# A change to a kernel

A Trainium2 kernel in Tile for eight cores. Each change is traced through the code before it is run; then its result is given, and at the end why.

## The inputs

From the reference program:

~~~python
kernel_name = 'mk_adaln_d1_jaxref_r4_e1bc7a'
_drawn_inputs = setup_float32
def setup_float32(seed: int=0):
    np.random.seed(seed)
    _w = jnp.asarray
    def _L0_attn_setup():
        import jax, jax.numpy as jnp
        import numpy as np
        B, S, HID = (4, 256, 256)
        H, D = (16, 64)
        NEG_INF = -10000000000.0
        def rope_alternate(inputs, position, min_timescale=1.0, max_timescale=10000.0):
            d = inputs.shape[-1]
            half = d // 2
            fraction = 2.0 * jnp.arange(half, dtype=jnp.float32) / d
            timescale = min_timescale * (max_timescale / min_timescale) ** fraction
            sinusoid = position[:, :, None, None] / timescale
            sin, cos = (jnp.sin(sinusoid), jnp.cos(sinusoid))
            first, second = jnp.split(inputs, 2, axis=-1)
            return jnp.concatenate([(first * cos - second * sin).astype(inputs.dtype), (second * cos + first * sin).astype(inputs.dtype)], axis=-1)
        key = jax.random.key(0)
        k1, k2, k3 = jax.random.split(key, 3)
        x = jax.random.normal(k1, (B, S, HID), dtype=jnp.float32)
        wqkv = jax.random.normal(k2, (HID, 3 * H * D), dtype=jnp.float32) * (1.0 / np.sqrt(HID))
        wo = jax.random.normal(k3, (H * D, HID), dtype=jnp.float32) * (1.0 / np.sqrt(H * D))
        return {'x': x, 'wqkv': wqkv, 'wo': wo}
    _L0_attn_in = _L0_attn_setup()
    def _L0_ffn_setup():
        import jax, jax.numpy as jnp
        import numpy as np
        NUM_EXPERTS = 8
        HIDDEN = 256
        FFN = 1024
        BATCH = 2
        SEQ = 512
        key = jax.random.key(0)
        k_x, k_g, k_u, k_d = jax.random.split(key, 4)
        scale_in = 1.0 / np.sqrt(HIDDEN)
        scale_mid = 1.0 / np.sqrt(FFN)
        return {'hidden_states': jax.random.normal(k_x, (BATCH, SEQ, HIDDEN), dtype=jnp.float32), 'Wg': jax.random.normal(k_g, (NUM_EXPERTS, HIDDEN, FFN), dtype=jnp.float32) * scale_in, 'Wu': jax.random.normal(k_u, (NUM_EXPERTS, HIDDEN, FFN), dtype=jnp.float32) * scale_in, 'Wd': jax.random.normal(k_d, (NUM_EXPERTS, FFN, HIDDEN), dtype=jnp.float32) * scale_mid}
    _L0_ffn_in = _L0_ffn_setup()
    _L0_c = _w((lambda *s: np.random.randn(*s).astype(np.float32) * 0.05)(8, 256))
    _L0_wmod = _w((lambda *s: np.random.randn(*s).astype(np.float32) * 0.05)(256, 6 * 256) * 256 ** (-0.5))
    _d = {'L0_attn_x': _L0_attn_in['x'], 'L0_attn_wqkv': _L0_attn_in['wqkv'], 'L0_attn_wo': _L0_attn_in['wo'], 'L0_ffn_Wg': _L0_ffn_in['Wg'], 'L0_ffn_Wu': _L0_ffn_in['Wu'], 'L0_ffn_Wd': _L0_ffn_in['Wd'], 'L0_c': _L0_c, 'L0_wmod': _L0_wmod}
    _x0 = _d['L0_attn_x']
    _d['L0_attn_x'] = jax.random.normal(jax.random.fold_in(jax.random.key(0), 1), (8, 512, 256), dtype=_x0.dtype)
    del _x0
    return _d
def setup_float32(seed=0):
    import zlib
    import numpy as np
    out = dict(_drawn_inputs(seed))
    spreads = {}
    factors = {}
    for name, (base, spread) in spreads.items():
        noise = np.random.default_rng([zlib.crc32(name.encode()), seed]).standard_normal(out[name].shape)
        drawn = base * np.exp(spread * noise) if base else spread * noise
        out[name] = jnp.asarray(drawn.astype(out[name].dtype))
    for name, factor in factors.items():
        out[name] = (out[name] * factor).astype(out[name].dtype)
    return out
def setup_inputs():
    return {k: jnp.asarray(v).astype(jnp.bfloat16) for k, v in setup_float32(0).items()}
~~~

## The kernel

This version passes the check below.

~~~python
import contextlib
import numpy as np
import ml_dtypes
import concourse.bass as bass
import concourse.tile as tile
from concourse import mybir
BF16 = mybir.dt.bfloat16
F32 = mybir.dt.float32
ALU = mybir.AluOpType
ACTF = mybir.ActivationFunctionType
P = 128
S = 512
NB = 4
HID = 256
KC = 2
H = 16
D = 64
FQ = H * D
E = 8
FFN = 1024
FT = FFN // P
EPS = 1e-5
def input_shard_spec():
    b = ("core_a", "core_b", "hbm")
    return {"L0_attn_x": (b, None, None), "L0_c": (b, None)}
def _rope_tables():
    half = D // 2
    fraction = 2.0 * np.arange(half, dtype=np.float64) / D
    timescale = 10000.0**fraction
    ang = np.arange(S, dtype=np.float64)[None, :] / timescale[:, None]
    cos, sin = np.cos(ang), np.sin(ang)
    ct = np.concatenate([cos] * 4, axis=0)
    st = np.concatenate([sin] * 4, axis=0)
    t = np.stack([ct, st, -st], axis=1).reshape(P, 3, 2, S // 2)
    return np.ascontiguousarray(t.transpose(0, 2, 1, 3)).reshape(P, 3 * S).astype(ml_dtypes.bfloat16)
class DstSplit:
    def __init__(self, parts):
        self.parts = parts
    def __getitem__(self, key):
        p, k, cols = key
        n = S // len(self.parts)
        a = cols.start // n
        return self.parts[a][p, k, cols.start - a * n : cols.stop - a * n]
def kernel(tc, ins, outs):
    nc = tc.nc
    x_d, wqkv_d, wo_d = ins["L0_attn_x"], ins["L0_attn_wqkv"], ins["L0_attn_wo"]
    wg_d, wu_d, wd_d = ins["L0_ffn_Wg"], ins["L0_ffn_Wu"], ins["L0_ffn_Wd"]
    c_d, wmod_d = ins["L0_c"], ins["L0_wmod"]
    out = outs[0]
    rope_d = nc.inline_tensor(_rope_tables(), name="rope_tables")
    with contextlib.ExitStack() as stack:
        stack.enter_context(tc.manual_schedule())
        cp = stack.enter_context(tc.sbuf_pool(name="const", bufs=1))
        ps = stack.enter_context(tc.psum_pool(name="ps", bufs=1))
        def bank(tag, shape, dtype, bufs=1):
            return ps.tile(shape, dtype, name=tag, tag=tag, bufs=bufs)
        x_sb = cp.tile([P, NB, HID], BF16, name="x_sb")
        c_sb = cp.tile([P, KC], BF16, name="c_sb")
        wmod_sb = cp.tile([P, KC, 6 * HID], BF16, name="wmod_sb", tag="W6")
        wqkv_sb = cp.tile([P, KC, 3 * FQ], BF16, name="wqkv_sb", tag="W12")
        rope_sb = cp.tile([P, 2, 3, S // 2], BF16, name="rope_sb")
        wo_sb = cp.tile([P, FT, HID], BF16, name="wo_sb")
        def load_x(eng, hb):
            eng.dma_start(out=x_sb[:, 2 * hb : 2 * hb + 2], in_=x_d[0, hb * 256 : (hb + 1) * 256].rearrange("(i p) d -> p i d", p=P))
        def load_wmod(eng, lo, hi):
            eng.dma_start(out=wmod_sb[:, :, lo:hi], in_=wmod_d[:, lo:hi].rearrange("(k p) f -> p k f", p=P))
        def load_wqkv(eng, lo, hi):
            eng.dma_start(out=wqkv_sb[:, :, lo:hi], in_=wqkv_d[:, lo:hi].rearrange("(k p) f -> p k f", p=P))
        def load_rope(a):
            nc.sync.dma_start(out=rope_sb[:, a], in_=rope_d[:, a * 3 * S // 2 : (a + 1) * 3 * S // 2].rearrange("p (t s) -> p t s", t=3))
        load_x(nc.sync, 0)
        nc.scalar.dma_start(out=c_sb[:], in_=c_d[0].rearrange("(k p) -> p k", p=P))
        load_wmod(nc.sync, 0, 512)
        load_wqkv(nc.sync, FQ, FQ + S)
        load_wqkv(nc.sync, 0, S)
        load_rope(0)
        load_wqkv(nc.sync, FQ + S, 2 * FQ)
        load_wqkv(nc.sync, S, FQ)
        load_x(nc.sync, 1)
        load_wqkv(nc.sync, 2 * FQ, 3 * FQ)
        load_wmod(nc.sync, 512, 1536)
        load_rope(1)
        nc.sync.dma_start(out=wo_sb[:], in_=wo_d.rearrange("(k p) f -> p k f", p=P))
        wg_sb = [cp.tile([P, KC, FFN], BF16, name=f"wg{e}") for e in range(E)]
        wu_sb = [cp.tile([P, KC, FFN], BF16, name=f"wu{e}") for e in range(E)]
        wd_sb = [cp.tile([P, FT, HID], BF16, name=f"wd{e}") for e in range(E)]
        def load_expert(e, what):
            dst, src = ((wg_sb, wg_d), (wu_sb, wu_d), (wd_sb, wd_d))[what]
            nc.sync.dma_start(out=dst[e][:], in_=src[e].rearrange("(k p) f -> p k f", p=P))
        for what in range(3):
            load_expert(0, what)
        wsrc = cp.tile([P, S], BF16, name="wsrc", tag="M1")
        keep = lambda n=1: warm_up(n, None)
        nc.vector.memset(wsrc[:], 0.0)
        ident = cp.tile([P, P], BF16, name="ident")
        nc.gpsimd.memset(ident[:], 0.0)
        nc.gpsimd.affine_select(out=ident[:], in_=ident[:], compare_op=ALU.not_equal, fill=1.0, base=0, pattern=[[-1, P]], channel_multiplier=1)
        mask = cp.tile([P, S], BF16, name="mask")
        nc.gpsimd.memset(mask[:], 0.0)
        nc.gpsimd.affine_select(out=mask[:, S - P : S], in_=mask[:, S - P : S], compare_op=ALU.is_ge, fill=-8e10, base=0, pattern=[[-1, P]], channel_multiplier=1)
        mhalf = cp.tile([P, NB], F32, name="mhalf")
        nc.gpsimd.memset(mhalf[:], -0.5)
        wk = stack.enter_context(tc.sbuf_pool(name="work", bufs=2))
        st = cp.tile([P, NB, 6], F32, name="st")
        mv = cp.tile([P, 2, NB, 2], F32, name="mv")
        rs = cp.tile([P, 2, NB], F32, name="rs")
        def layer_norm_T(src, blocks, dstT, which):
            layer_norm_stats(src, blocks, which)
            layer_norm_apply(src, blocks, dstT, which)
        def layer_norm_stats(src, blocks, which):
            b0, b1 = blocks[0], blocks[-1] + 1
            for b in blocks:
                sb = wk.tile([P, 6], F32, name="bst", tag="bst")
                nc.vector.bn_stats(sb[:], src[:, b, :])
                nc.vector.bn_aggr(mv[:, which, b, :], sb[:])
            nc.vector.tensor_scalar(rs[:, which, b0:b1], in0=mv[:, which, b0:b1, 1], scalar1=EPS, scalar2=None, op0=ALU.add)
            nc.gpsimd.tensor_tensor(rs[:, which, b0:b1], in0=rs[:, which, b0:b1], in1=mhalf[:, b0:b1], op=ALU.pow)
        def layer_norm_xn(src, b, which):
            xn = wk.tile([P, HID], BF16, name="xn")
            nc.vector.tensor_scalar(xn[:], in0=src[:, b, :], scalar1=mv[:, which, b, 0:1], scalar2=rs[:, which, b : b + 1], op0=ALU.subtract, op1=ALU.mult)
            return xn
        def layer_norm_tr(xn, tag="mx"):
            tp = bank(tag, [P, KC, P], BF16, 2 if tag in "gu" else 1)
            for k in range(KC):
                nc.tensor.transpose(tp[:, k, :], xn[:, k * P : (k + 1) * P], ident[:])
            return tp
        def layer_norm_x(src, b, which, tag="mx"):
            return layer_norm_tr(layer_norm_xn(src, b, which), tag)
        def layer_norm_affine(tp, b, dstT, which, on_dve=False, split=False):
            for k in range(KC):
                if on_dve or (split and k == 1):
                    nc.vector.tensor_scalar(dstT[:, k, b * P : (b + 1) * P], in0=tp[:, k, :], scalar1=modT[which][:, 2 + k : 3 + k], scalar2=modT[which][:, k : k + 1], op0=ALU.mult, op1=ALU.add)
                    continue
                nc.scalar.activation(dstT[:, k, b * P : (b + 1) * P], tp[:, k, :], ACTF.Identity, scale=modT[which][:, 2 + k : 3 + k], bias=modT[which][:, k : k + 1])
        def layer_norm_apply(src, blocks, dstT, which, tag="mx"):
            for b in blocks:
                layer_norm_affine(layer_norm_x(src, b, which, tag), b, dstT, which)
        HS = S // 2
        qT = [cp.tile([P, H // 4, 2, HS], BF16, name=f"qT{a}") for a in range(2)]
        kT = [cp.tile([P, H // 4, 2, HS], BF16, name=f"kT{a}") for a in range(2)]
        v_sb = [cp.tile([P, H, D + 1], BF16, name=f"v{b}", tag=f"v{b}") for b in range(NB)]
        for b in range(NB):
            nc.gpsimd.memset(v_sb[b][:, :, D : D + 1], 1.0)
        hT = [cp.tile([P, KC, HS], BF16, name=f"hT{a}") for a in range(2)]
        h2T = [cp.tile([P, KC, P], BF16, name=f"h2T{b}") for b in range(NB)]
        x1 = [cp.tile([P, HID], F32, name=f"x1{b}") for b in range(NB)]
        def qk_unit(a, which, tg, dve_add=False, tag="g"):
            dst, base = ((kT[a], FQ), (qT[a], 0))[which]
            A = bank(tag, [P, 2, HS], F32, 2)
            for s_ in range(2):
                c0 = base + (2 * tg + s_) * P
                for k in range(KC):
                    nc.tensor.matmul(A[:, s_, :], lhsT=wperm[:, k, c0 : c0 + P], rhs=hT[a][:, k, :], start=(k == 0), stop=(k == KC - 1))
            a_sb = wk.tile([P, 2, HS], BF16, name="a_sb", tag="hh", bufs=4)
            def evac():
                nc.scalar.copy(a_sb[:], A[:])
            def rope():
                t1 = wk.tile([P, 2, HS], BF16, name="t1", tag="s")
                t2 = wk.tile([P, 2, HS], BF16, name="t2", tag="u_sb")
                nc.vector.tensor_tensor(t1[:], in0=a_sb[:], in1=rope_sb[:, a, 0, :].unsqueeze(1).to_broadcast([P, 2, HS]), op=ALU.mult)
                nc.vector.tensor_tensor(t2[:], in0=a_sb[:], in1=rope_sb[:, a, 1:3, :], op=ALU.mult)
                (nc.vector if dve_add else nc.gpsimd).tensor_tensor(dst[:, tg, :, :], in0=t1[:], in1=t2[:, ::-1, :], op=ALU.add)
            return evac, rope
        def v_unit(b, hh, later=False, tag="g"):
            a = b // 2
            vp = bank(tag, [P, S], F32, 2)
            for k in range(KC):
                nc.tensor.matmul(vp[:], lhsT=hT[a][:, k, (b % 2) * P : (b % 2 + 1) * P], rhs=wqkv_sb[:, k, 2 * FQ + hh * S : 2 * FQ + (hh + 1) * S], start=(k == 0), stop=(k == KC - 1))
            def evac(eng=nc.scalar.copy):
                eng(v_sb[b][:, hh * 8 : (hh + 1) * 8, :D], vp[:].rearrange("p (h d) -> p h d", d=D))
            if later:
                return evac
            evac()
        GH = 4
        class Attn:
            def __init__(self, i, wide, late=99):
                self.i, self.W = i, (i + 1) * P
                self.wide, self.late = wide, late
                self.nmax = wk.tile([P, H], F32, name="nmax")
                self.rc = wk.tile([P, H], F32, name="rc")
                self.cx = wk.tile([P, H, D], BF16, name="cx", bufs=1)
                self.lgs, self.mls, self.pTs, self.cps, self.ctps = {}, {}, {}, {}, {}
            def mx(self, shape, dtype):
                return bank("acc" if self.wide and shape[1] == GH else "mx", shape, dtype)
            def lg(self, p):
                i, W = self.i, self.W
                if i == 0 and p in (1, 3):
                    banks = [bank(t, [P, S], F32) for t in ("mx", "acc")]
                elif self.wide and p % 2 and p < self.late:
                    banks = [bank("u", [P, S], F32, 2) for _ in range(2)]
                else:
                    banks = [bank(f"lg{o}", [P, S], F32) for o in range(2)]
                tg, j0 = p // 2, (p % 2) * 2
                for half in range((i + 2) // 2):
                    c0, c1 = half * HS, min(W, (half + 1) * HS)
                    for s_ in range(2):
                        for o in range(2):
                            r0 = (j0 + o) * 32
                            nc.tensor.matmul(banks[o][:, c0:c1], lhsT=qT[i // 2][r0 : r0 + 32, tg, s_, (i % 2) * P : (i % 2 + 1) * P], rhs=kT[half][r0 : r0 + 32, tg, s_, : c1 - c0], start=(s_ == 0), stop=(s_ == 1), tile_position=(r0, 0))
                self.lgs[p] = banks
            def ttr(self, p):
                W = self.W
                if self.wide:
                    pair = wk.tile([P, 2, HS], F32, name="mlp", tag="ml")
                    tiles = [pair[:, o, :] for o in range(2)]
                else:
                    tiles = [wk.tile([P, S], F32, name="ml", tag="ml") for o in range(2)]
                for o, lg in enumerate(self.lgs.pop(p)):
                    h = 2 * p + o
                    nc.vector.tensor_tensor_reduce(out=tiles[o][:, :W], in0=lg[:, :W], in1=mask[:, S - W : S], scale=-0.125, scalar=3.0e38, op0=ALU.add, op1=ALU.min, accum_out=self.nmax[:, h : h + 1])
                    self.mls[h] = tiles[o]
            def ex(self, p):
                i, W = self.i, self.W
                if p % 2 == 0:
                    self.pr = wk.tile([P, GH, W], BF16, name="pr", tag="pr")
                for o in range(2):
                    h = 2 * p + o
                    nc.scalar.activation(self.pr[:, h % GH, :], self.mls.pop(h)[:, :W], ACTF.Exp, scale=-1.0, bias=self.nmax[:, h : h + 1])
                if p % 2:
                    pT = wk.tile([P, GH * (i + 1), P], BF16, name="pT", tag="t" if self.i == 0 and p % 4 == 1 else "pT")
                    nc.sync.dma_start_transpose(pT[:], self.pr[:].rearrange("p g w -> p (g w)"))
                    next_load(self, p)
                    self.pTs[p // 2] = pT
            def pv(self, g, tag=None):
                i, pT = self.i, self.pTs.pop(g)
                cps = bank(tag, [P, GH, D + 1], F32) if tag else self.mx([P, GH, D + 1], F32)
                for j in range(GH):
                    h = g * GH + j
                    for kb in range(i + 1):
                        nc.tensor.matmul(cps[:, j, :], lhsT=pT[:, j * (i + 1) + kb, :], rhs=v_sb[kb][:, h, :], start=(kb == 0), stop=(kb == i))
                self.cps[g] = cps
            def cxn(self, g):
                cps = self.cps.pop(g)
                sl = slice(g * GH, (g + 1) * GH)
                nc.vector.reciprocal(self.rc[:, sl], cps[:, :, D])
                nc.vector.tensor_tensor(self.cx[:, sl, :], in0=cps[:, :, :D], in1=self.rc[:, sl].unsqueeze(2).to_broadcast([P, GH, D]), op=ALU.mult)
            def ctp(self, g):
                cxf = self.cx[:].rearrange("p h d -> p (h d)")
                ctp = self.mx([P, 2, P], BF16)
                if g == 0:
                    self.cxT = wk.tile([P, FT, P], BF16, name="cxT", bufs=1)
                for k in range(2):
                    nc.tensor.transpose(ctp[:, k, :], cxf[:, (2 * g + k) * P : (2 * g + k + 1) * P], ident[:])
                self.ctps[g] = ctp
            def cte(self, g):
                nc.scalar.copy(self.cxT[:, 2 * g : 2 * g + 2], self.ctps.pop(g)[:])
            def wo(self, lo=0, hi=FT):
                if lo == 0:
                    self.wop = bank("u", [P, HID], F32, 2) if self.wide else bank("mx", [P, HID], F32)
                for k in range(lo, hi):
                    nc.tensor.matmul(self.wop[:], lhsT=self.cxT[:, k, :], rhs=wo_sb[:, k, :], start=(k == 0), stop=(k == FT - 1))
            def res(self):
                i, wop = self.i, self.wop
                nc.vector.tensor_tensor(x1[i][:], in0=wop[:], in1=x_sb[:, i, :], op=ALU.add)
                layer_norm_stats(X1(), [i], 1)
        class X1:
            def __getitem__(self, key):
                return x1[key[1]][:, :]
        LAG = 2
        class Ffn:
            def __init__(self, units):
                self.units = units
                self.hh, self.acc = {}, {}
                self.seen = {}
            def up(self, n):
                blk, e, f = self.units[n]
                g = bank("g", [P, 4, P], F32, 2)
                u = bank("u", [P, 4, P], F32, 2)
                for dstp, w in ((g, wg_sb[e]), (u, wu_sb[e])):
                    for j in range(4):
                        for k in range(KC):
                            nc.tensor.matmul(dstp[:, j, :], lhsT=w[:, k, (f + j) * P : (f + j + 1) * P], rhs=h2T[blk][:, k, :], start=(k == 0), stop=(k == KC - 1))
                self.g, self.u = g, u
                self.t = wk.tile([P, 4, P], F32, name="t")
                nc.scalar.activation(self.t[:], g[:], ACTF.Tanh, scale=0.5)
            def gate(self, n, pool_h):
                s = wk.tile([P, 4, P], BF16, name="s")
                hh = wk.tile([P, 4, P], BF16, name="hh", bufs=4)
                if pool_h:
                    u_sb = wk.tile([P, 4, P], BF16, name="u_sb")
                    nc.scalar.copy(u_sb[:], self.u[:])
                nc.vector.scalar_tensor_tensor(s[:], in0=self.t[:], scalar=1.0, in1=self.g[:], op0=ALU.add, op1=ALU.mult)
                if pool_h:
                    nc.gpsimd.tensor_tensor(hh[:], in0=s[:], in1=u_sb[:], op=ALU.mult)
                else:
                    nc.vector.tensor_tensor(hh[:], in0=s[:], in1=self.u[:], op=ALU.mult)
                self.hh[n] = hh
            def down(self, n):
                if n < 0:
                    return
                blk, e, f = self.units[n]
                hh = self.hh.pop(n)
                a = blk // 2
                first = a not in self.acc
                if first:
                    self.acc[a] = bank(("acc", "lg0")[a], [P, 2, HID], F32)
                self.seen[blk] = self.seen.get(blk, 0) + 1
                for j in range(4):
                    nc.tensor.matmul(self.acc[a][:, blk % 2, :], lhsT=hh[:, j, :], rhs=wd_sb[e][:, f + j, :], start=(first and j == 0), stop=(self.seen[blk] == 2 * E and j == 3), skip_group_check=True)
        mines = {}
        def finish_blocks(acc, blocks, tag, last=False):
            nb = len(blocks)
            a = blocks[0] // 2
            if a not in mines:
                mines[a] = cp.tile([P, 2, HID], BF16, name=f"mine{a}", tag=f"M{a}")
            c0 = blocks[0] % 2
            mine = mines[a][:, c0 : c0 + nb, :]
            for b in blocks:
                tmp = wk.tile([P, HID], F32, name="tmp2", tag="tmp", bufs=1)
                nc.vector.tensor_tensor(tmp[:], in0=acc[:, b % 2, :], in1=gates[:, 1, :], op=ALU.mult)
                nc.vector.tensor_tensor(mines[a][:, b % 2, :], in0=tmp[:], in1=x1[b][:], op=ALU.add)
            every = cp.tile([P, 8, nb * HID], BF16, name=f"every{blocks[0]}", tag=tag)
            with tc.collective(replica_groups=[list(range(8))], shared_outs=[every[:]], sems=1) as cc:
                (recv,) = cc.sems
                inc = cc.remote_dma_broadcast_einops(every[:], mine.rearrange("p b d -> p (b d)"), remote_sem=recv, repeat="R p f -> S p R f")
                cc.wait_inc(recv, inc, acquire=[every[:]])
            r0 = blocks[0] * P
            for q in range(2):
                for b in range(nb):
                    (nc.scalar if last and q else nc.sync).dma_start(out=out[q * 4 : q * 4 + 4, r0 + b * P : r0 + (b + 1) * P].rearrange("r p d -> p r d"), in_=every[:, q * 4 : q * 4 + 4, b * HID : (b + 1) * HID])
        warm = bank("acc", [P, S], F32)
        def warm_up(n, warm=warm):
            warm = warm or bank("g", [P, S], F32, 2)
            for _ in range(n):
                nc.tensor.matmul(warm[:], lhsT=wsrc[:, :P], rhs=wsrc[:], start=True, stop=True)
        warm_up(8)
        layer_norm_stats(x_sb, [0, 1], 0)
        sc = cp.tile([P, KC], BF16, name="sc")
        scb = cp.tile([P, 2, KC, P], BF16, name="scb", tag="M0")
        modT = [cp.tile([P, 4], F32, name=f"modT{j}") for j in range(2)]
        gates = cp.tile([P, 2, HID], F32, name="gates")
        if True:
            th = wk.tile([P, KC], F32, name="th", bufs=1)
            nc.scalar.activation(th[:], c_sb[:], ACTF.Tanh, scale=0.5)
            tw = wk.tile([P, KC], F32, name="tw", bufs=1)
            nc.vector.scalar_tensor_tensor(tw[:], in0=th[:], scalar=1.0, in1=c_sb[:], op0=ALU.add, op1=ALU.mult)
            nc.vector.tensor_scalar(sc[:], in0=tw[:], scalar1=0.5, scalar2=None, op0=ALU.mult)
            lo = wk.tile([P, KC], F32, name="lo", bufs=1)
            nc.vector.scalar_tensor_tensor(lo[:], in0=tw[:], scalar=0.5, in1=sc[:], op0=ALU.mult, op1=ALU.subtract)
            nc.vector.tensor_copy(scb[:, 0], sc[:].unsqueeze(2).to_broadcast([P, KC, P]))
            nc.vector.tensor_copy(scb[:, 1], lo[:].unsqueeze(2).to_broadcast([P, KC, P]))
        def mod_columns(j0, vecs):
            mp = bank("mx", [P, 4], F32)
            for j, vec in enumerate(vecs):
                for hh in range(KC):
                    for k in range(KC):
                        nc.tensor.matmul(mp[:, 2 * j + hh : 2 * j + hh + 1], lhsT=wmod_sb[:, k, vec * HID + hh * P : vec * HID + hh * P + P], rhs=sc[:, k : k + 1], start=(k == 0), stop=(k == KC - 1))
            m = modT[j0 // 4]
            nc.vector.tensor_copy(m[:, 0:2], mp[:, 0:2])
            nc.vector.tensor_scalar(m[:, 2:4], in0=mp[:, 2:4], scalar1=1.0, scalar2=None, op0=ALU.add)
        mod_columns(0, (0, 1))
        warm_up(3)
        tps = [layer_norm_x(x_sb, b, 0, f"lg{b}") for b in range(2)]
        warm_up(4)
        wperm = cp.tile([P, KC, 2 * FQ], BF16, name="wperm", tag="W8")
        def build_wperm(base, hf, eng):
            c0 = base + hf * S
            for k in range(KC):
                src = wqkv_sb[:, k, c0 : c0 + S].rearrange("p (g j s c) -> p s g j c", g=2, j=4, s=2)
                dst = wperm[:, k, c0 : c0 + S].rearrange("p (g s j c) -> p s g j c", g=2, s=2, j=4)
                for s_ in range(2):
                    eng.tensor_copy(dst[:, s_], src[:, s_])
        def gate_mm(j):
            vec = (2, 5)[j]
            gp = bank("g", [P, HID], F32, 2)
            for q in range(2):
                for k in range(KC):
                    nc.tensor.matmul(gp[:], lhsT=scb[:, q, k, :], rhs=wmod_sb[:, k, vec * HID : (vec + 1) * HID], start=(q == 0 and k == 0), stop=(q == 1 and k == KC - 1))
            nc.scalar.copy(gates[:, j, :], gp[:])
        def gate_fix(j):
            g_ = gates[:, j, :]
            sg = wk.tile([P, HID], F32, name="sg", tag="tmp", bufs=1)
            nc.gpsimd.tensor_scalar(sg[:], in0=g_, scalar1=0.0, scalar2=2.0, op0=ALU.is_ge, op1=ALU.mult)
            nc.gpsimd.tensor_scalar(sg[:], in0=sg[:], scalar1=-1.0, scalar2=None, op0=ALU.add)
            nc.gpsimd.tensor_tensor(g_, in0=sg[:], in1=g_, op=ALU.mult)
            nc.gpsimd.tensor_scalar(g_, in0=g_, scalar1=0.25, scalar2=(1.0 if j == 0 else 0.5), op0=ALU.max, op1=ALU.mult)
            nc.gpsimd.tensor_tensor(g_, in0=sg[:], in1=g_, op=ALU.mult)
        def fold_gate():
            for k in range(0, FT, 2):
                w = wo_sb[:, k : k + 2, :]
                nc.gpsimd.tensor_tensor(w, in0=w, in1=gates[:, 0, :].unsqueeze(1).to_broadcast([P, 2, HID]), op=ALU.mult)
        loads = [(e, w) for e in range(1, E) for w in range(3)]
        def slot_load():
            load_expert(*loads.pop(0))
        def next_load(at, p):
            n = (1, 1, 0, 0)[at.i]
            if at.i == 0 and p > 3:
                n = 0 if p == 5 else 2
            for _ in range(n):
                if loads:
                    load_expert(*loads.pop(0))
        build_wperm(FQ, 0, nc.vector)
        build_wperm(0, 0, nc.gpsimd)
        build_wperm(FQ, 1, nc.gpsimd)
        build_wperm(0, 1, nc.gpsimd)
        for b in range(2):
            layer_norm_affine(tps[b], b, DstSplit(hT), 0, b == 1)
        K, Q = 0, 1
        pend = []
        def unit(a, which, tg, dve_add=False, tag="g"):
            evac, rope = qk_unit(a, which, tg, dve_add, tag)
            evac()
            pend.append(rope)
        def flush(n=1):
            for _ in range(n):
                if pend:
                    pend.pop(0)()
        at0, at1 = Attn(0, True), Attn(1, True, 4)
        ats = [(at0, p) for p in range(8)] + [(at1, p) for p in range(8)]
        def lg_idx(n):
            if n < 16:
                ats[n][0].lg(ats[n][1])
        unit(0, K, 0, True)
        unit(0, Q, 0, True, "u")
        flush()
        unit(0, K, 1)
        flush()
        unit(0, Q, 1, False, "u")
        lg_idx(0)
        flush()
        unit(0, K, 2, True)
        lg_idx(1)
        flush()
        unit(0, Q, 2, False, "u")
        at0.ttr(0)
        at0.ex(0)
        flush()
        unit(0, K, 3)
        at0.ttr(1)
        at0.ex(1)
        flush()
        lg_idx(2)
        unit(0, Q, 3, False, "u")
        lg_idx(3)
        at0.ttr(2)
        at0.ex(2)
        flush()
        v_unit(0, 0)
        at0.ttr(3)
        at0.ex(3)
        flush()
        lg_idx(4)
        v_unit(0, 1)
        lg_idx(5)
        seq = {}
        def at_idx(n, *fns):
            seq.setdefault(n, []).extend(fns)
        layer_norm_stats(x_sb, [2, 3], 0)
        gate_mm(0)
        gate_fix(0)
        fold_gate()
        ln0 = {}
        pre = {}
        at_idx(4, lambda: at0.pv(0))
        at_idx(5, lambda: at0.cxn(0))
        at_idx(6, lambda: at0.pv(1), lambda: at0.ctp(0), lambda: at0.cte(0))
        at_idx(7, lambda: at0.cxn(1), lambda: v_unit(1, 0), lambda: at0.pv(2))
        at_idx(8, lambda: at0.ctp(1), lambda: at0.cte(1), lambda: v_unit(1, 1), lambda: at0.cxn(2))
        at_idx(9, lambda: at0.ctp(2), lambda: at0.cte(2), lambda: layer_norm_apply(x_sb, [2], DstSplit(hT), 0, "g"), lambda: at0.pv(3))
        at_idx(10, lambda: at0.cxn(3), lambda: mod_columns(4, (3, 4)), lambda: at0.ctp(3), lambda: at0.cte(3), lambda: at0.wo())
        at_idx(11, lambda: at0.res(), lambda: layer_norm_apply(x_sb, [3], DstSplit(hT), 0, "g"), lambda: unit(1, K, 0), lambda: at1.pv(0))
        pre[12] = [lambda: ln0.update(tp=layer_norm_x(X1(), 0, 1)), lambda: layer_norm_affine(ln0["tp"], 0, DstSplit(h2T), 1, split=True)]
        at_idx(12, lambda: at1.cxn(0), flush)
        NIDX = 13
        for n in range(4, NIDX):
            at, p = ats[n]
            at.ttr(p)
            if n + 2 < NIDX:
                lg_idx(n + 2)
            for fn in pre.get(n, []):
                fn()
            at.ex(p)
            for fn in seq.get(n, []):
                fn()
        at0.wide = at1.wide = False
        at2, at3 = Attn(2, False), Attn(3, False)
        FS = [0, 4]
        units = [(0, e, f) for e in range(6) for f in FS] + [(1, e, f) for e in range(6) for f in FS]
        units += [(b, e, f) for e in (6, 7) for b in (0, 1) for f in FS]
        units += [(b, e, f) for b in (2, 3) for e in range(E) for f in FS]
        ffn = Ffn(units)
        NP = len(units)
        frontE, frontA, frontD, back = {}, {}, {}, {}
        def at_slot(d, n, *fns):
            d.setdefault(n, []).extend(fns)
        def pair(at, p, n):
            at_slot(back, n, lambda: (at.lg(p), at.ttr(p)))
            at_slot(frontA, n + 1, lambda: at.ex(p))
        mx_used = set()
        def mx_slot(n):
            while n in mx_used:
                n += 1
            mx_used.add(n)
            return n
        def fin(at, g, n):
            n = mx_slot(n)
            at_slot(back, n, lambda: at.pv(g))
            return fin2(at, g, n + 1)
        def fin2(at, g, n):
            at_slot(frontD, n, lambda: at.cxn(g))
            n = mx_slot(n)
            at_slot(back, n, lambda: at.ctp(g))
            at_slot(frontE, n + 1, lambda: at.cte(g))
            return n + 1
        def ln_stage(i, n):
            st_ = {}
            n = mx_slot(n)
            at_slot(frontD, n, lambda: st_.update(xn=layer_norm_xn(X1(), i, 1)))
            at_slot(back, n, lambda: st_.update(tp=layer_norm_tr(st_["xn"])))
            at_slot(frontE, n + 1, lambda: layer_norm_affine(st_["tp"], i, DstSplit(h2T), 1))
        def close(at, i, n):
            n = mx_slot(n)
            at_slot(back, n, at.wo)
            at_slot(frontD, n + 1, at.res)
            ln_stage(i, n + 3)
        def qk(which, tg, n):
            d = {}
            at_slot(back, n, lambda: d.update(f=qk_unit(1, which, tg, False, "gu"[which])))
            at_slot(frontE, n + 1, lambda: d["f"][0]())
            at_slot(frontD, n + 2, lambda: d["f"][1]())
        def vu(b, hh, n):
            d = {}
            at_slot(back, n, lambda: d.update(f=v_unit(b, hh, True, "gu"[hh])))
            at_slot(frontE, n + 1, lambda: d["f"]())
        for n in range(13):
            at_slot(frontA, n, slot_load)
        pair(at1, 5, 0)
        pair(at1, 6, 1)
        pair(at1, 7, 2)
        n = mx_slot(0)
        at_slot(back, n, lambda: at1.ctp(0))
        at_slot(frontE, n + 1, lambda: at1.cte(0))
        fin(at1, 1, 1)
        fin(at1, 2, 4)
        close(at1, 1, fin(at1, 3, 6))
        s2 = [6, 8, 9, 11, 12, 14, 15, 17]
        s3 = [18, 20, 21, 23, 24, 26, 27, 29]
        for m, n in enumerate((3, 5, 6, 8, 9, 11, 12)):
            qk((m + 1) % 2, (m + 1) // 2, n)
        vu(2, 0, 4)
        vu(2, 1, 7)
        vu(3, 0, 14)
        vu(3, 1, 16)
        for at, sl in ((at2, s2), (at3, s3)):
            for p in range(8):
                pair(at, p, sl[p])
            for g in range(4):
                n = fin(at, g, max(sl[2 * g + 1] + 4, 9 if at is at2 else 0))
            close(at, at.i, n)
        at_slot(back, 37, lambda: gate_mm(1), lambda: gate_fix(1))
        at_slot(back, 42, lambda: finish_blocks(ffn.acc[0], [0, 1], "W12"))
        at_slot(back, 51, lambda: finish_blocks(ffn.acc[1], [2], "W8"))
        for n in range(NP):
            for fn in frontE.pop(n, []):
                fn()
            ffn.up(n)
            for fn in frontA.pop(n, []):
                fn()
            for fn in frontD.pop(n, []):
                fn()
            ffn.gate(n, n < 36 and n % 4 != 3)
            ffn.down(n - LAG)
            for fn in back.pop(n, []):
                fn()
        assert not frontE and not frontA and not frontD and not back
        for n in range(NP - LAG, NP):
            ffn.down(n)
        finish_blocks(ffn.acc[1], [3], "W6", True)
~~~

## The check

Each version is built for the chip and then run in the instruction-level simulator with its race detector on. The run must end, and the outputs must be finite and agree with the reference within bounds. A version can fail by a data race, a semaphore race, a deadlock, NaN or inf, wrong values, a read of memory that it has not written, or a refusal by the build. The simulator fills memory that was never written with NaN and refuses most reads of bytes that still belong to an earlier tile. Tile gives a tile its slot at its first write; tiles of one tag take their slots in the order in which the code first writes them, while other ready work may be reordered; a deadlock over slots is found when the kernel is built.

## Change 1, to the kernel above

~~~diff
--- before.py
+++ after.py
@@ -246,7 +246,7 @@
                 nc.scalar.copy(self.cxT[:, 2 * g : 2 * g + 2], self.ctps.pop(g)[:])
             def wo(self, lo=0, hi=FT):
                 if lo == 0:
-                    self.wop = bank("u", [P, HID], F32, 2) if self.wide else bank("mx", [P, HID], F32)
+                    self.wop = bank("acc" if self.wide else "mx", [P, HID], F32)
                 for k in range(lo, hi):
                     nc.tensor.matmul(self.wop[:], lhsT=self.cxT[:, k, :], rhs=wo_sb[:, k, :], start=(k == 0), stop=(k == FT - 1))
             def res(self):
@@ -273,15 +273,15 @@
                 self.g, self.u = g, u
                 self.t = wk.tile([P, 4, P], F32, name="t")
                 nc.scalar.activation(self.t[:], g[:], ACTF.Tanh, scale=0.5)
-            def gate(self, n, pool_h):
+            def gate(self, n, mode):
                 s = wk.tile([P, 4, P], BF16, name="s")
                 hh = wk.tile([P, 4, P], BF16, name="hh", bufs=4)
-                if pool_h:
+                if mode != "psum":
                     u_sb = wk.tile([P, 4, P], BF16, name="u_sb")
                     nc.scalar.copy(u_sb[:], self.u[:])
                 nc.vector.scalar_tensor_tensor(s[:], in0=self.t[:], scalar=1.0, in1=self.g[:], op0=ALU.add, op1=ALU.mult)
-                if pool_h:
-                    nc.gpsimd.tensor_tensor(hh[:], in0=s[:], in1=u_sb[:], op=ALU.mult)
+                if mode != "psum":
+                    (nc.gpsimd if mode == "pool" else nc.vector).tensor_tensor(hh[:], in0=s[:], in1=u_sb[:], op=ALU.mult)
                 else:
                     nc.vector.tensor_tensor(hh[:], in0=s[:], in1=self.u[:], op=ALU.mult)
                 self.hh[n] = hh
@@ -298,17 +298,17 @@
                 for j in range(4):
                     nc.tensor.matmul(self.acc[a][:, blk % 2, :], lhsT=hh[:, j, :], rhs=wd_sb[e][:, f + j, :], start=(first and j == 0), stop=(self.seen[blk] == 2 * E and j == 3), skip_group_check=True)
         mines = {}
-        def finish_blocks(acc, blocks, tag, last=False):
-            nb = len(blocks)
-            a = blocks[0] // 2
+        def finish_evac(acc, b, add):
+            a = b // 2
             if a not in mines:
                 mines[a] = cp.tile([P, 2, HID], BF16, name=f"mine{a}", tag=f"M{a}")
+            tmp = wk.tile([P, HID], F32, name="tmp2", tag="tmp", bufs=1)
+            nc.vector.tensor_tensor(tmp[:], in0=acc[:, b % 2, :], in1=gates[:, 1, :], op=ALU.mult)
+            add.tensor_tensor(mines[a][:, b % 2, :], in0=tmp[:], in1=x1[b][:], op=ALU.add)
+        def finish_blocks(blocks, tag, last=False):
+            nb = len(blocks)
             c0 = blocks[0] % 2
-            mine = mines[a][:, c0 : c0 + nb, :]
-            for b in blocks:
-                tmp = wk.tile([P, HID], F32, name="tmp2", tag="tmp", bufs=1)
-                nc.vector.tensor_tensor(tmp[:], in0=acc[:, b % 2, :], in1=gates[:, 1, :], op=ALU.mult)
-                nc.vector.tensor_tensor(mines[a][:, b % 2, :], in0=tmp[:], in1=x1[b][:], op=ALU.add)
+            mine = mines[blocks[0] // 2][:, c0 : c0 + nb, :]
             every = cp.tile([P, 8, nb * HID], BF16, name=f"every{blocks[0]}", tag=tag)
             with tc.collective(replica_groups=[list(range(8))], shared_outs=[every[:]], sems=1) as cc:
                 (recv,) = cc.sems
@@ -452,16 +452,14 @@
         ln0 = {}
         pre = {}
         at_idx(4, lambda: at0.pv(0))
-        at_idx(5, lambda: at0.cxn(0))
-        at_idx(6, lambda: at0.pv(1), lambda: at0.ctp(0), lambda: at0.cte(0))
-        at_idx(7, lambda: at0.cxn(1), lambda: v_unit(1, 0), lambda: at0.pv(2))
-        at_idx(8, lambda: at0.ctp(1), lambda: at0.cte(1), lambda: v_unit(1, 1), lambda: at0.cxn(2))
-        at_idx(9, lambda: at0.ctp(2), lambda: at0.cte(2), lambda: layer_norm_apply(x_sb, [2], DstSplit(hT), 0, "g"), lambda: at0.pv(3))
-        at_idx(10, lambda: at0.cxn(3), lambda: mod_columns(4, (3, 4)), lambda: at0.ctp(3), lambda: at0.cte(3), lambda: at0.wo())
-        at_idx(11, lambda: at0.res(), lambda: layer_norm_apply(x_sb, [3], DstSplit(hT), 0, "g"), lambda: unit(1, K, 0), lambda: at1.pv(0))
-        pre[12] = [lambda: ln0.update(tp=layer_norm_x(X1(), 0, 1)), lambda: layer_norm_affine(ln0["tp"], 0, DstSplit(h2T), 1, split=True)]
-        at_idx(12, lambda: at1.cxn(0), flush)
-        NIDX = 13
+        at_idx(5, lambda: at0.cxn(0), lambda: layer_norm_apply(x_sb, [2], DstSplit(hT), 0, "g"))
+        at_idx(6, lambda: at0.pv(1), lambda: at0.ctp(0), lambda: at0.cte(0), lambda: layer_norm_apply(x_sb, [3], DstSplit(hT), 0, "g"))
+        at_idx(7, lambda: at0.cxn(1), lambda: at0.pv(2), lambda: unit(1, K, 0))
+        at_idx(8, lambda: at0.ctp(1), lambda: at0.cte(1), lambda: at0.cxn(2), lambda: unit(1, Q, 0), flush, lambda: v_unit(1, 0))
+        at_idx(9, lambda: at0.pv(3), lambda: at0.ctp(2), lambda: at0.cte(2), lambda: unit(1, K, 1), flush, lambda: v_unit(1, 1))
+        at_idx(10, lambda: at0.cxn(3), lambda: at0.ctp(3), lambda: at0.cte(3), lambda: unit(1, Q, 1), lambda: at0.wo(), flush, lambda: mod_columns(4, (3, 4)))
+        at_idx(11, lambda: at0.res(), lambda: unit(1, K, 2), lambda: v_unit(2, 0), lambda: unit(1, Q, 2), lambda: v_unit(2, 1), lambda: ln0.update(tp=layer_norm_x(X1(), 0, 1)), lambda: layer_norm_affine(ln0["tp"], 0, DstSplit(h2T), 1, split=True), lambda: flush(9))
+        NIDX = 12
         for n in range(4, NIDX):
             at, p = ats[n]
             at.ttr(p)
@@ -480,11 +478,12 @@
         units += [(b, e, f) for b in (2, 3) for e in range(E) for f in FS]
         ffn = Ffn(units)
         NP = len(units)
-        frontE, frontA, frontD, back = {}, {}, {}, {}
+        frontE, frontA, frontD, back, backL, backD, backT = {}, {}, {}, {}, {}, {}, {}
         def at_slot(d, n, *fns):
             d.setdefault(n, []).extend(fns)
         def pair(at, p, n):
-            at_slot(back, n, lambda: (at.lg(p), at.ttr(p)))
+            at_slot(backL, n, lambda: at.lg(p))
+            at_slot(backT, n, lambda: at.ttr(p))
             at_slot(frontA, n + 1, lambda: at.ex(p))
         mx_used = set()
         def mx_slot(n):
@@ -495,9 +494,9 @@
         def fin(at, g, n):
             n = mx_slot(n)
             at_slot(back, n, lambda: at.pv(g))
+            at_slot(backD, n, lambda: at.cxn(g))
             return fin2(at, g, n + 1)
         def fin2(at, g, n):
-            at_slot(frontD, n, lambda: at.cxn(g))
             n = mx_slot(n)
             at_slot(back, n, lambda: at.ctp(g))
             at_slot(frontE, n + 1, lambda: at.cte(g))
@@ -524,22 +523,17 @@
             at_slot(frontE, n + 1, lambda: d["f"]())
         for n in range(13):
             at_slot(frontA, n, slot_load)
-        pair(at1, 5, 0)
-        pair(at1, 6, 1)
-        pair(at1, 7, 2)
-        n = mx_slot(0)
-        at_slot(back, n, lambda: at1.ctp(0))
-        at_slot(frontE, n + 1, lambda: at1.cte(0))
-        fin(at1, 1, 1)
+        for p in range(4, 8):
+            pair(at1, p, p - 4)
+        fin(at1, 0, 0)
+        fin(at1, 1, 2)
         fin(at1, 2, 4)
         close(at1, 1, fin(at1, 3, 6))
-        s2 = [6, 8, 9, 11, 12, 14, 15, 17]
-        s3 = [18, 20, 21, 23, 24, 26, 27, 29]
-        for m, n in enumerate((3, 5, 6, 8, 9, 11, 12)):
-            qk((m + 1) % 2, (m + 1) // 2, n)
-        vu(2, 0, 4)
-        vu(2, 1, 7)
-        vu(3, 0, 14)
+        s2 = [5, 6, 8, 9, 11, 12, 14, 15]
+        s3 = [17, 18, 20, 21, 23, 24, 26, 27]
+        qk(K, 3, 4)
+        qk(Q, 3, 7)
+        vu(3, 0, 13)
         vu(3, 1, 16)
         for at, sl in ((at2, s2), (at3, s3)):
             for p in range(8):
@@ -548,8 +542,11 @@
                 n = fin(at, g, max(sl[2 * g + 1] + 4, 9 if at is at2 else 0))
             close(at, at.i, n)
         at_slot(back, 37, lambda: gate_mm(1), lambda: gate_fix(1))
-        at_slot(back, 42, lambda: finish_blocks(ffn.acc[0], [0, 1], "W12"))
-        at_slot(back, 51, lambda: finish_blocks(ffn.acc[1], [2], "W8"))
+        at_slot(frontD, 42, lambda: finish_evac(ffn.acc[0], 0, nc.gpsimd))
+        at_slot(frontD, 43, lambda: finish_evac(ffn.acc[0], 1, nc.gpsimd))
+        at_slot(back, 44, lambda: finish_blocks([0, 1], "W12"))
+        at_slot(frontD, 51, lambda: finish_evac(ffn.acc[1], 2, nc.gpsimd))
+        at_slot(back, 52, lambda: finish_blocks([2], "W8"))
         for n in range(NP):
             for fn in frontE.pop(n, []):
                 fn()
@@ -558,11 +555,13 @@
                 fn()
             for fn in frontD.pop(n, []):
                 fn()
-            ffn.gate(n, n < 36 and n % 4 != 3)
+            ffn.gate(n, "dve" if n >= 36 else "psum" if n % 4 == 3 else "pool")
             ffn.down(n - LAG)
-            for fn in back.pop(n, []):
-                fn()
-        assert not frontE and not frontA and not frontD and not back
+            for d in (back, backL, backD, backT):
+                for fn in d.pop(n, []):
+                    fn()
+        assert not back and not backL and not backD and not backT and not frontE and not frontA and not frontD and not back
         for n in range(NP - LAG, NP):
             ffn.down(n)
-        finish_blocks(ffn.acc[1], [3], "W6", True)
+        finish_evac(ffn.acc[1], 3, nc.vector)
+        finish_blocks([3], "W6", True)
~~~

### Trace

1. The hunks in order.
- `wo`: the wide output tile moves from tag "u" (2 bufs) to "acc" (1 buf).
- `gate`: `pool_h` becomes a mode. "dve" copies u to `u_sb` and multiplies on the Vector engine.
- `finish_blocks` is split. `finish_evac` writes `tmp2` and `mines[a]`, with the add on a chosen engine.
- The index schedule moves layer norms 2 and 3, six block-half-1 q/k units and the v units of blocks 1 and 2 into n = 5..11. `NIDX` goes from 13 to 12.
- `pair` is split into `backL` (lg) and `backT` (ttr). `cxn` moves from `frontD` n+1 to `backD` n.
- The slot lists change: at1 pairs 4..7, s2, s3, qk and vu.
- The final evacuations go to `frontD` 42, 43 and 51, the broadcasts to 44 and 52.

2. "acc" is one bank. Can `wo` meet a live tile there? at0 is wide, so its pv tiles use "acc": pv(0) n=4, cxn(0) n=5; pv(1) n=6, cxn(1) n=7; pv(2) after it in n=7, cxn(2) n=8; pv(3) n=9, cxn(3) first in n=10. `at0.wo()` follows in n=10, and `at0.res()` reads it in n=11. `self.acc[0]` is first written by down(0) in slot 2. Every reader precedes the next writer in the code. at1 has `wide = False` by then, so its `wo` goes to "mx".

3. "u" in the index loop. lg(5) takes both banks before the loop and ttr at n=5 reads them. lg_idx(7) comes after that ttr, lg_idx(9) after the ttr of n=7, and lg_idx(11) after the ttr of n=9. Those are at0 p7, at1 p1 and at1 p3, and the last is read at n=11. The new `unit(1, Q, ...)` calls pass no tag, so they use "g" and each is copied out at once. No "u" tile is requested while both are unread. lg0/lg1 alternate the same way: lg_idx(6), (8), (10) at n=4, 6, 8, each behind its ttr.

4. "mx" in the loop: ctp/cte pairs at n=6, 8, 9, 10, then `mod_columns(4, ...)`, whose tile is copied on the spot, then the tp of `layer_norm_x(X1(), 0, 1)` at n=11, consumed by the next lambda. That layer norm follows `res`, which computes its statistics, and modT[1] from n=10. h2T[0] is thus written before up(0).

5. Data order of the moved units. `unit(1, K, 0)` in n=7 reads hT[1]; blocks 2 and 3 are written in n=5 and n=6, after `layer_norm_stats(x_sb, [2, 3], 0)`. K and Q of tg 0, 1, 2 are built in n=7..11 and tg 3 by `qk(K, 3, 4)` and `qk(Q, 3, 7)`. Ropes: `pend` gains K0 at n=7, Q0 at 8 (flush K0), K1 at 9 (flush Q0), Q1 at 10 (flush K1), then K2 and Q2 at 11. `flush(9)` drains the three left. At most three `a_sb` are live in a tag of four. at2 p0 in slot 5 reads tg 0; p6 in slot 14 reads tg 3, roped by slot 9.

6. v tiles. at1.pv(0) now runs in slot 0 and reads v_sb[1], written at n=8 and 9. at2.pv(0) reads v_sb[2], written at n=11. v_sb[3] comes from slots 13 and 16 with copies at 14 and 17; at3.pv(0) is in slot 22. Nothing reads an unwritten half.

7. Run `mx_slot` by hand.
- at1: pv 0, ctp 1; 2, 3; 4, 5; 6, 7; wo 8; ln 11.
- at2: 10, 12 (11 is taken); 13, 14; 16, 17; 19, 20; wo 21; ln 24.
- at3: 22, 23; 25, 26; 28, 29; 31, 32; wo 33; ln 36.

Each pv tile is read by cxn in the same slot, since `backD` follows `back`. Each ctp or tp tile is read at `frontE` of the next slot, and wo at `frontD` of the next. Each "mx" tile is free before the next one. h2T[1] is written in `frontE` 12, ahead of `ffn.up(12)`, the first unit of block 1. h2T[2] comes at 25 for unit 32, h2T[3] at 37 for unit 48.

8. "pT" has two slots. at0 p3 and p7 are consumed at n=6 and 9; at1 p1 and p3 are made at n=9 and 11. at1 p5 in `frontA` 2 needs pv(0), slot 0; p7 in `frontA` 4 needs pv(1), slot 2. at2 makes its four at 7, 10, 13, 16, needing pvs of slots 4, 6, 10, 13. at3 at 19, 22, 25, 28 needs 16, 19, 22, 25. All are earlier. The single `cx` and `cxT` also hand over in order: at2 cxn(0) 10 after at1 ctp(3) 7, and at3 cxn(0) 22 after at2 ctp(3) 20. cxT: at2 cte(0) 13 after wo 8, at3 cte(0) 24 after wo 21.

9. "ml": at1 p4 now uses two tiles per pair, because wide is off. ttr sits in `backT` n and ex in `frontA` n+1, so consecutive slots such as 5 and 6 free both before the next ttr.

10. Expert loads: could the unconditional `loads.pop(0)` run dry? There are 21. at0 takes 1+1+0+2 = 4, at1 takes 4, slots 0..12 take 13; the last pop finds one. The e3 weights are loads 7 to 9, issued by slot 2 before up(6); e4's wg and wu, 10 and 11, by slot 3 before up(8); e5's, 13 and 14, by slot 5 before up(10).

11. Gate: "dve" reads s and u_sb, both bf16 in SBUF. u is rounded to bf16 as in the pool units, so the numbers change little. `hh` around the qk units: a_sb at slot 5 needs hh1, freed by down(1) in slot 3, and a_sb frees at `frontD` 6.

12. Evacuation. Block 0 and 1 units end at 31, so down(31) is in slot 33, before 42. Block 2 ends at 47, down in slot 49, before 51. `finish_evac(..., nc.gpsimd)` reads tmp and x1, both F32 in SBUF; the Trainium skill's PSUM page forbids GpSimd a PSUM operand, and only `nc.vector` reads acc. mine0 shares M0 with scb, last read by gate_mm(1) in slot 37. The single "tmp" is freed by the Pool add before slot 43 writes it again. In slot 51 DVE reads the bank block 3 is filling; that is a same-tile pair, which Tile orders, as the Trainium skill's PSUM page requires by bank and quadrant. Bits are untouched by that read.

13. W12, W8 and W6 reuse: wqkv is last read in slot 16, wperm in slot 7, wmod in slot 37, before slots 44, 52 and the end. All slot keys are below 64, so the asserts hold.

14. Every reused slot has its last reader ahead of the next writer in code order, so no cycle appears. The riskiest new access is at0's output tile in "acc"; `at0.cxn(3)` ahead of `at0.wo()` and `at0.res()` ahead of slot 2's down close it. The version is forecast to pass.

Verdict before the run: it passes the check (chance of passing: 90 in 100).

### Result

The version passed the check.

## Why change 1 passed

A near version deadlocked:

~~~text
concourse.bass_interp.DeadlockException: Deadlock detected!
Tile u_657 (needed by I-658, InstMatmult from kernel.py::251) is waiting for a slot of tag 'u' (without tag= or offset=, a tile's tag is its name) of pool 'ps' (bufs=2); all of that tag's slots are held by u_602, u_603.
If the tiles on a line above must be live at the same time, raise bufs= for their tag or give some of them another tag.
Core 0, ins I-659, InstMatmult from kernel.py::251 deadlocked waiting for instruction I-658, InstMatmult from kernel.py::251 to start in instruction I-659
[cut]
~~~

From that version to this one:

~~~diff
--- before.py
+++ after.py
@@ -247,5 +247,5 @@
             def wo(self, lo=0, hi=FT):
                 if lo == 0:
-                    self.wop = bank("u", [P, HID], F32, 2) if self.wide else bank("mx", [P, HID], F32)
+                    self.wop = bank("acc" if self.wide else "mx", [P, HID], F32)
                 for k in range(lo, hi):
                     nc.tensor.matmul(self.wop[:], lhsT=self.cxT[:, k, :], rhs=wo_sb[:, k, :], start=(k == 0), stop=(k == FT - 1))
~~~

The easiest break is at n = 10. `lg_idx(11)`, issued at n = 9, is at1's p = 3; `p < self.late` holds with late = 4, so it takes both "u" banks, and `at.ttr(p)` reads them only at n = 11. Between those points stands `at0.wo()`, now followed by `flush` and `mod_columns(4, (3, 4))`.

With `wo` on "u", a cycle follows from the code. `wo`'s matmul waits for a "u" slot, hence for ttr(11) on the Vector engine. That ttr stands behind `nc.vector.tensor_copy(m[:, 0:2], mp[:, 0:2])`, which waits for `mod_columns` matmuls queued on TensorE behind `wo`.

The message puts I-658 at line 251, which by the hunk that begins at line 247 is `wo`'s matmul, so u_657 is `wo`'s tile. The last two "u" tiles written ahead of it in the code are p = 3's pair, so these are u_602 and u_603, which hold both slots.

`bank("acc" if self.wide else "mx", [P, HID], F32)` removes the wait: "acc" last held pv(3), read by `at0.cxn(3)`, first in n = 10's list.

In the kernel before the change `wo` also used "u", but `mod_columns` preceded it and nothing on the Vector engine stood between `wo` and ttr(11) that needed later TensorE work.

The deciding rule, from the message and the code: under `tc.manual_schedule()`, when all of a tag's slots are held, the release of at least one of them must not depend on work queued behind the instruction waiting for it.

The trace in hindsight. Step 2 decided it: it followed "acc" through pv(3), `cxn(3)`, `wo` and `res`, and step 3 placed the "u" reads at n = 5, 7, 9 and 11. Recounted from the code: the mx slots of step 7, the pT needs of step 8, the 21 loads of step 10 and the down slots 33 and 49 of step 12 all hold.

The trace did not spell out that `mod_columns` now sits behind `wo`, which is what made "u" fatal in the near version. The passed check settles the slot doubts of steps 2 to 4 and 7 to 9, since a deadlock over slots is found when the kernel is built; no run on the chip is shown.

To carry over. When work is reordered around a matmul that waits for a PSUM slot, find the instruction that releases the slot and check that nothing ahead of it on its engine needs matmuls queued behind the waiting one.
